# Attention phase: the low half of the context split moves from the vector engine to the pool engine, through an SBUF copy made by the scalar engine

A Trainium2 kernel in raw Bass, reviewed for correctness before it was run.

## The reference

~~~python
import numpy as np
import jax
import jax.numpy as jnp
def _softmax(x, axis=-1):
    return jax.nn.softmax(x, axis=axis)
def _gelu(x):
    return jax.nn.gelu(x, approximate=True)
def _silu(x):
    return jax.nn.silu(x)
def _sigmoid(x):
    return jax.nn.sigmoid(x)
def _layernorm(x, axis=-1, eps=1e-05):
    m = jnp.mean(x, axis=axis, keepdims=True)
    v = jnp.var(x, axis=axis, keepdims=True)
    return (x - m) / jnp.sqrt(v + eps)
def _scatter_add(tgt, idx, src, axis=0):
    return tgt.at[idx].add(src)
def _segment_sum(src, seg, n):
    return jax.ops.segment_sum(src, seg, n)
kernel_name = 'mk_flamingo_gated_d2_seqx_r4_67c017'
def setup_inputs(seed: int=0):
    np.random.seed(seed)
    _w = jnp.asarray
    def _rec_inputs():
        import jax
        import jax.numpy as jnp
        _rk = jax.random.key(seed)
        x = -0.0002928 + 1 * jax.random.normal(jax.random.fold_in(_rk, 1), (4, 512, 512), jnp.float32)
        _lenS = 512 - jax.random.randint(jax.random.fold_in(_rk, 7), (4,), 0, max(1, 512 // 4) + 1, jnp.int32)
        _lenS2 = 512 - jax.random.randint(jax.random.fold_in(_rk, 8), (4,), 0, max(1, 512 // 4) + 1, jnp.int32)
        _ctx_512P = jax.random.normal(jax.random.fold_in(_rk, 11), (4, 16, 128), jnp.float32)
        _ctx_512c = jax.random.dirichlet(jax.random.fold_in(_rk, 511), 0.3 * jnp.ones((16,), jnp.float32), (4, 512))
        _ctx_512t = jnp.einsum('bsk,bkd->bsd', _ctx_512c, _ctx_512P)
        _ctx_512t = _ctx_512t * jax.lax.rsqrt(jnp.mean(jnp.square(_ctx_512t)) + 1e-12) * 0.953939
        ctx_512 = 0.000227908 + 0.99994 * (_ctx_512t + 0.3 * jax.random.normal(jax.random.fold_in(_rk, 611), (4, 512, 128), jnp.float32))
        _g = jax.random.normal(jax.random.fold_in(_rk, 9001), (2, 2), jnp.float32)
        _g = jnp.sign(_g) * jnp.maximum(jnp.abs(_g), 1.0) + (_g == 0) * 1.0
        g_xattn = _g[0]
        g_ffn = _g[1]
        return (x, ctx_512, g_xattn, g_ffn)
    x, ctx_512, g_xattn, g_ffn = _rec_inputs()
    def _L0_xattn_setup():
        import jax, jax.numpy as jnp
        import numpy as np
        B, S, L = (2, 256, 256)
        DIM_Q, H, K, D_C, D_CQ, R = (512, 16, 128, 128, 384, 64)
        def _rope_tables(length, dim):
            inv = 1.0 / 10000.0 ** (jnp.arange(0, dim, 2, dtype=jnp.float32) / dim)
            f = jnp.arange(length, dtype=jnp.float32)[:, None] * inv[None, :]
            sin = jnp.repeat(jnp.sin(f), 2, axis=-1)
            cos = jnp.repeat(jnp.cos(f), 2, axis=-1)
            return (sin, cos)
        def _rotate_half(x):
            half = x.shape[-1] // 2
            return jnp.concatenate([-x[..., half:], x[..., :half]], axis=-1)
        def _apply_rope(x, sin, cos):
            return x * cos + _rotate_half(x) * sin
        key = jax.random.key(seed)
        ks = jax.random.split(key, 8)
        return {'hidden_q': jax.random.normal(ks[0], (B, S, DIM_Q), jnp.float32), 'kv_c': jax.random.normal(ks[1], (B, L, D_C), jnp.float32), 'Wq': jax.random.normal(ks[2], (H * K, DIM_Q), jnp.float32) / np.sqrt(DIM_Q).astype(np.float32), 'w_kc_q': jax.random.normal(ks[3], (H, K, D_CQ), jnp.float32) / np.sqrt(K).astype(np.float32), 'w_kc_kv': jax.random.normal(ks[4], (H, K, D_C), jnp.float32) / np.sqrt(K).astype(np.float32), 'W_qr': jax.random.normal(ks[5], (H, D_CQ, R), jnp.float32) / np.float32(np.sqrt(D_CQ) * np.sqrt(R)), 'W_kr': jax.random.normal(ks[6], (H, D_C, R), jnp.float32) / np.sqrt(D_C).astype(np.float32), 'Wo': jax.random.normal(ks[7], (DIM_Q, H * K), jnp.float32) / np.sqrt(H * K).astype(np.float32)}
    _L0_xattn_all = _L0_xattn_setup()
    _L0_xattn_in = {k: v for k, v in _L0_xattn_all.items() if k in ('Wq', 'w_kc_q', 'w_kc_kv', 'W_qr', 'W_kr', 'Wo')}
    del _L0_xattn_all
    def _L0_ffn_setup():
        import jax, jax.numpy as jnp
        import numpy as np
        HIDDEN = 512
        INTER = 1376
        LUT_SIZE = 16
        def _ghost_linear(x, idx, lut):
            w = lut[idx]
            return jnp.einsum('bsh,oh->bso', x, w)
        key = jax.random.key(seed)
        k_x, k_lut, k_g, k_u, k_d = jax.random.split(key, 5)
        x = jax.random.normal(k_x, (2, 1024, HIDDEN), dtype=jnp.float32)
        lut = jax.random.normal(k_lut, (LUT_SIZE,), dtype=jnp.float32) * 0.02
        gate_idx = jax.random.randint(k_g, (INTER, HIDDEN), 0, LUT_SIZE, dtype=jnp.int32)
        up_idx = jax.random.randint(k_u, (INTER, HIDDEN), 0, LUT_SIZE, dtype=jnp.int32)
        down_idx = jax.random.randint(k_d, (HIDDEN, INTER), 0, LUT_SIZE, dtype=jnp.int32)
        return {'x': x, 'lut': lut, 'gate_idx': gate_idx, 'up_idx': up_idx, 'down_idx': down_idx}
    _L0_ffn_all = _L0_ffn_setup()
    _L0_ffn_in = {k: v for k, v in _L0_ffn_all.items() if k in ('lut', 'gate_idx', 'up_idx', 'down_idx')}
    del _L0_ffn_all
    def _L1_xattn_setup():
        import jax, jax.numpy as jnp
        import numpy as np
        B, N, D = (16, 512, 128)
        H = 4
        TOP_K_RATIO = 0.3
        key = jax.random.key(seed)
        k1, k2, k3, k4 = jax.random.split(key, 4)
        h = jax.random.normal(k1, (B, N, D), dtype=jnp.float32)
        adj_raw = jax.random.uniform(k2, (B, N, N), dtype=jnp.float32)
        lim = 1.0 / np.sqrt(D)
        Wq = jax.random.uniform(k3, (D, D), minval=-lim, maxval=lim, dtype=jnp.float32)
        Wk = jax.random.uniform(k4, (D, D), minval=-lim, maxval=lim, dtype=jnp.float32)
        gamma_raw = jnp.float32(-0.85)
        return {'h': h, 'adj_raw': adj_raw, 'Wq': Wq, 'Wk': Wk, 'gamma_raw': gamma_raw}
    _L1_xattn_all = _L1_xattn_setup()
    _L1_xattn_in = {k: v for k, v in _L1_xattn_all.items() if k in ('Wq', 'Wk', 'gamma_raw')}
    del _L1_xattn_all
    def _L1_ffn_setup():
        import jax, jax.numpy as jnp
        import numpy as np
        B, S, D = (2, 512, 512)
        F = 256
        E = 64
        K = 8
        C = 256
        NORM_TOPK = False
        def _moe(x, gate_w, w_gate, w_up, w_down):
            b, s, d = x.shape
            T = b * s
            x2 = x.reshape(T, d)
            logits = x2 @ gate_w.T
            probs = jax.nn.softmax(logits.astype(jnp.float32), axis=-1)
            top_w, top_i = jax.lax.top_k(probs, K)
            if NORM_TOPK:
                top_w = top_w / jnp.sum(top_w, axis=-1, keepdims=True)
            top_w = top_w.astype(x.dtype)
            flat_e = top_i.reshape(-1)
            flat_w = top_w.reshape(-1)
            tok = jnp.arange(T * K) // K
            onehot = jax.nn.one_hot(flat_e, E, dtype=jnp.int32)
            pos = jnp.sum(jnp.cumsum(onehot, axis=0) * onehot, axis=-1) - 1
            valid = pos < C
            loc = flat_e * C + jnp.minimum(pos, C - 1)
            flat_w = jnp.where(valid, flat_w, 0.0)
            safe_loc = jnp.where(valid, loc, E * C)
            xg = jnp.zeros((E * C + 1, d), dtype=x.dtype).at[safe_loc].set(x2[tok])[:E * C]
            xg = xg.reshape(E, C, d)
            h = jax.nn.silu(jnp.einsum('ecd,edf->ecf', xg, w_gate)) * jnp.einsum('ecd,edf->ecf', xg, w_up)
            y = jnp.einsum('ecf,efd->ecd', h, w_down).reshape(E * C, d)
            y_tok = y[loc] * flat_w[:, None]
            out = jnp.zeros((T, d), dtype=x.dtype).at[tok].add(y_tok)
            return out.reshape(b, s, d)
        key = jax.random.key(seed)
        ks = jax.random.split(key, 5)
        scale = 0.02
        return {'hidden_states': jax.random.normal(ks[0], (B, S, D), dtype=jnp.float32), 'gate_w': jax.random.normal(ks[1], (E, D), dtype=jnp.float32) * scale, 'w_gate': jax.random.normal(ks[2], (E, D, F), dtype=jnp.float32) * scale, 'w_up': jax.random.normal(ks[3], (E, D, F), dtype=jnp.float32) * scale, 'w_down': jax.random.normal(ks[4], (E, F, D), dtype=jnp.float32) * scale}
    _L1_ffn_all = _L1_ffn_setup()
    _L1_ffn_in = {k: v for k, v in _L1_ffn_all.items() if k in ('gate_w', 'w_gate', 'w_up', 'w_down')}
    del _L1_ffn_all
    return {'x': x, 'ctx_512': ctx_512, 'g_xattn': g_xattn, 'g_ffn': g_ffn, 'L0_xattn_Wq': _L0_xattn_in['Wq'], 'L0_xattn_w_kc_q': _L0_xattn_in['w_kc_q'], 'L0_xattn_w_kc_kv': _L0_xattn_in['w_kc_kv'], 'L0_xattn_W_qr': _L0_xattn_in['W_qr'], 'L0_xattn_W_kr': _L0_xattn_in['W_kr'], 'L0_xattn_Wo': _L0_xattn_in['Wo'], 'L0_ffn_lut': _L0_ffn_in['lut'], 'L0_ffn_gate_idx': _L0_ffn_in['gate_idx'], 'L0_ffn_up_idx': _L0_ffn_in['up_idx'], 'L0_ffn_down_idx': _L0_ffn_in['down_idx'], 'L1_xattn_Wq': _L1_xattn_in['Wq'], 'L1_xattn_Wk': _L1_xattn_in['Wk'], 'L1_xattn_gamma_raw': _L1_xattn_in['gamma_raw'], 'L1_ffn_gate_w': _L1_ffn_in['gate_w'], 'L1_ffn_w_gate': _L1_ffn_in['w_gate'], 'L1_ffn_w_up': _L1_ffn_in['w_up'], 'L1_ffn_w_down': _L1_ffn_in['w_down']}
def reference(x, ctx_512, g_xattn, g_ffn, L0_xattn_Wq, L0_xattn_w_kc_q, L0_xattn_w_kc_kv, L0_xattn_W_qr, L0_xattn_W_kr, L0_xattn_Wo, L0_ffn_lut, L0_ffn_gate_idx, L0_ffn_up_idx, L0_ffn_down_idx, L1_xattn_Wq, L1_xattn_Wk, L1_xattn_gamma_raw, L1_ffn_gate_w, L1_ffn_w_gate, L1_ffn_w_up, L1_ffn_w_down):
    import jax
    import jax.numpy as jnp
    def _L0_xattn_ref(hidden_q, kv_c, Wq, w_kc_q, w_kc_kv, W_qr, W_kr, Wo):
        import jax, jax.numpy as jnp
        import numpy as np
        B, S, L = (2, 256, 256)
        DIM_Q, H, K, D_C, D_CQ, R = (512, 16, 128, 128, 384, 64)
        def _rope_tables(length, dim):
            inv = 1.0 / 10000.0 ** (jnp.arange(0, dim, 2, dtype=jnp.float32) / dim)
            f = jnp.arange(length, dtype=jnp.float32)[:, None] * inv[None, :]
            sin = jnp.repeat(jnp.sin(f), 2, axis=-1)
            cos = jnp.repeat(jnp.cos(f), 2, axis=-1)
            return (sin, cos)
        def _rotate_half(x):
            half = x.shape[-1] // 2
            return jnp.concatenate([-x[..., half:], x[..., :half]], axis=-1)
        def _apply_rope(x, sin, cos):
            return x * cos + _rotate_half(x) * sin
        Bv, Sv, _ = hidden_q.shape
        _, Lv, _ = kv_c.shape
        q_hk = (hidden_q @ Wq.T).reshape(Bv, Sv, H, K)
        q_big = jnp.einsum('bshk,hkq->bshq', q_hk, w_kc_q)
        sin_q, cos_q = _rope_tables(Sv, D_CQ)
        q_big = _apply_rope(q_big, sin_q[None, :, None, :], cos_q[None, :, None, :])
        sin_k, cos_k = _rope_tables(Lv, D_C)
        kv_r = _apply_rope(kv_c, sin_k[None], cos_k[None])
        q_r = jnp.einsum('bshq,hqr->bhsr', q_big, W_qr)
        k_r = jnp.einsum('bld,hdr->bhlr', kv_r, W_kr)
        scores = jnp.einsum('bhsr,bhlr->bhsl', q_r, k_r)
        attn = jax.nn.softmax(scores, axis=-1)
        ctx_c = jnp.einsum('bhsl,bld->bhsd', attn, kv_r)
        ctx_lat = jnp.einsum('bhsd,hkd->bhsk', ctx_c, w_kc_kv)
        ctx = ctx_lat.transpose(0, 2, 1, 3).reshape(Bv, Sv, H * K)
        return ctx @ Wo.T
    def _L0_ffn_ref(x, lut, gate_idx, up_idx, down_idx):
        import jax, jax.numpy as jnp
        import numpy as np
        HIDDEN = 512
        INTER = 1376
        LUT_SIZE = 16
        def _ghost_linear(x, idx, lut):
            w = lut[idx]
            return jnp.einsum('bsh,oh->bso', x, w)
        gate = _ghost_linear(x, gate_idx, lut)
        up = _ghost_linear(x, up_idx, lut)
        h = jax.nn.silu(gate) * up
        return _ghost_linear(h, down_idx, lut)
    def _L1_xattn_ref(h, adj_raw, Wq, Wk, gamma_raw):
        import jax, jax.numpy as jnp
        import numpy as np
        B, N, D = (16, 512, 128)
        H = 4
        TOP_K_RATIO = 0.3
        b, n, dm = h.shape
        d = dm // H
        Q = (h @ Wq.T).reshape(b, n, H, d).transpose(0, 2, 1, 3)
        K = (h @ Wk.T).reshape(b, n, H, d).transpose(0, 2, 1, 3)
        sim = jnp.einsum('bhnd,bhmd->bnm', Q, K) / (jnp.sqrt(jnp.float32(d)) * H)
        k = max(1, int(n * TOP_K_RATIO))
        topk_vals = jax.lax.top_k(sim, k)[0]
        threshold = topk_vals[:, :, -1:]
        sparse_mask = (sim >= threshold).astype(sim.dtype)
        A_learned = jax.nn.sigmoid(sim) * sparse_mask
        A_learned = (A_learned + jnp.swapaxes(A_learned, -1, -2)) * 0.5
        gamma = jax.nn.sigmoid(gamma_raw)
        return (1.0 - gamma) * adj_raw + gamma * A_learned
    def _L1_ffn_ref(hidden_states, gate_w, w_gate, w_up, w_down):
        import jax, jax.numpy as jnp
        import numpy as np
        B, S, D = (2, 512, 512)
        F = 256
        E = 64
        K = 8
        C = 256
        NORM_TOPK = False
        def _moe(x, gate_w, w_gate, w_up, w_down):
            b, s, d = x.shape
            T = b * s
            x2 = x.reshape(T, d)
            logits = x2 @ gate_w.T
            probs = jax.nn.softmax(logits.astype(jnp.float32), axis=-1)
            top_w, top_i = jax.lax.top_k(probs, K)
            if NORM_TOPK:
                top_w = top_w / jnp.sum(top_w, axis=-1, keepdims=True)
            top_w = top_w.astype(x.dtype)
            flat_e = top_i.reshape(-1)
            flat_w = top_w.reshape(-1)
            tok = jnp.arange(T * K) // K
            onehot = jax.nn.one_hot(flat_e, E, dtype=jnp.int32)
            pos = jnp.sum(jnp.cumsum(onehot, axis=0) * onehot, axis=-1) - 1
            valid = pos < C
            loc = flat_e * C + jnp.minimum(pos, C - 1)
            flat_w = jnp.where(valid, flat_w, 0.0)
            safe_loc = jnp.where(valid, loc, E * C)
            xg = jnp.zeros((E * C + 1, d), dtype=x.dtype).at[safe_loc].set(x2[tok])[:E * C]
            xg = xg.reshape(E, C, d)
            h = jax.nn.silu(jnp.einsum('ecd,edf->ecf', xg, w_gate)) * jnp.einsum('ecd,edf->ecf', xg, w_up)
            y = jnp.einsum('ecf,efd->ecd', h, w_down).reshape(E * C, d)
            y_tok = y[loc] * flat_w[:, None]
            out = jnp.zeros((T, d), dtype=x.dtype).at[tok].add(y_tok)
            return out.reshape(b, s, d)
        return _moe(hidden_states, gate_w, w_gate, w_up, w_down)
    x = x + jnp.tanh(g_xattn[0]) * _L0_xattn_ref(_layernorm(x, axis=-1), ctx_512, L0_xattn_Wq, L0_xattn_w_kc_q, L0_xattn_w_kc_kv, L0_xattn_W_qr, L0_xattn_W_kr, L0_xattn_Wo)
    x = x + jnp.tanh(g_ffn[0]) * _L0_ffn_ref(_layernorm(x, axis=-1), L0_ffn_lut, L0_ffn_gate_idx, L0_ffn_up_idx, L0_ffn_down_idx)
    x = x + jnp.tanh(g_xattn[1]) * _L1_xattn_ref(ctx_512, _layernorm(x, axis=-1), L1_xattn_Wq, L1_xattn_Wk, L1_xattn_gamma_raw)
    x = x + jnp.tanh(g_ffn[1]) * _L1_ffn_ref(_layernorm(x, axis=-1), L1_ffn_gate_w, L1_ffn_w_gate, L1_ffn_w_up, L1_ffn_w_down)
    return x
_drawn_inputs = setup_inputs
def setup_inputs(seed=0):
    import zlib
    import numpy as np
    out = dict(_drawn_inputs(seed))
    spreads = {'g_ffn': (-1.0, 0.6)}
    factors = {'L1_ffn_gate_w': 5.178,
     'L1_ffn_w_gate': 4.015,
     'L1_ffn_w_up': 3.955,
     'L1_ffn_w_down': 3.897}
    for name, (base, spread) in spreads.items():
        noise = np.random.default_rng([zlib.crc32(name.encode()), seed]).standard_normal(out[name].shape)
        drawn = base * np.exp(spread * noise) if base else spread * noise
        out[name] = jnp.asarray(drawn.astype(out[name].dtype))
    for name, factor in factors.items():
        out[name] = (out[name] * factor).astype(out[name].dtype)
    return out
~~~

## The kernel before

This version passed the check below.

Parts that the change does not touch are left out, as marked.

~~~python
from contextlib import ExitStack
import numpy as np
import concourse.bass as bass
from concourse import mybir
ALU = mybir.AluOpType
ACT = mybir.ActivationFunctionType
F32 = mybir.dt.float32
F32R = mybir.dt.float32r
BF16 = mybir.dt.bfloat16
I32 = mybir.dt.int32
U32 = mybir.dt.uint32
AX = mybir.AxisListType.X
P = 128
BATCH, SEQ, DIM = 4, 512, 512
T = BATCH * SEQ
TILES = T // P
KT = DIM // P
SEQ_T = SEQ // P
HEADS, HK, D_C, D_CQ, ROT = 16, 128, 128, 384, 64
QT = D_CQ // P
UNITS = HEADS * BATCH
INTER = 1376
FT = (INTER + P - 1) // P
LUT = 16
PICKS = 4
GU_W = 2 * KT * P
F_W = GU_W + DIM
LUT_W = FT * F_W
LUT_CHUNK = LUT_W // HEADS
TOP = int(SEQ * 0.3)
ROUNDS = (TOP - 1) // 8
AFF_SCALE = 1.0 / (float(np.sqrt(np.float32(32))) * 4)
EXPERTS, CHOSEN, CAP, FE = 64, 8, 256, 256
FET = FE // P
HALVES = CAP // P
EPS = 1e-5
LOWEST = -3.0e38
# ... lines 38 to 56 left out
def scoped(nc, stack):
    def sb(name, shape, dt=F32):
        return stack.enter_context(nc.sbuf_tensor(name, shape, dt))
    def banks(name, n):
        return [stack.enter_context(nc.psum_tensor(f"{name}{i}", [P, 512], F32)) for i in range(n)]
    def sem(name):
        return stack.enter_context(nc.semaphore(name))
# ... lines 64 to 81 left out
def phase_prepare(nc, a, x_sb, xT, kvT, kv, ident, g):
    with ExitStack() as stack:
        sb, banks, sem = scoped(nc, stack)
        GROUP = HEADS // BATCH
# ... lines 86 to 137 left out
        def _(sp):
# ... lines 139 to 143 left out
            for dst, src in ((ttab, a["ttab"]), (stab, a["stab"]),
                             (tok, a["ctx"].rearrange("(i p) d -> p i d", p=P))):
                sp.dma_start(dst, src).then_inc(s_kv, 16)
            for src, dst in ((a["g_xattn"], g["raw"][:, 0:2]), (a["g_ffn"], g["raw"][:, 2:4]),
# ... lines 148 to 210 left out
        def _(act):
# ... lines 212 to 216 left out
            for k in range(2 * BATCH):
                act.wait_ge(s_qk, k + 1)
                n, dst = k // 2, (qaT, kaT)[k % 2]
                act.activation(dst[:, n * SEQ:(n + 1) * SEQ], ps[4 + k % 4][:, :], ACT.Copy).then_inc(s_qkc, 1)
            act.wait_ge(s_gate, 64)
            act.activation(g["th"][:, 0:4], g["raw"][:, 0:4], ACT.Tanh).then_inc(s_tanh, 1)
            act.activation(g["th"][:, 4:5], g["raw"][:, 4:5], ACT.Tanh, scale=0.5).then_inc(s_tanh, 1)
            act.wait_ge(s_tanh, 2)
            for n in range(BATCH):
                for h in range(n * GROUP, (n + 1) * GROUP):
                    act.wait_ge(s_fold, 2 * h + 1)
                    act.activation(w1[:, h, :], ps[2 * (h % 2)][:, 0:D_CQ], ACT.Copy).then_inc(s_foldc, 1)
                    act.wait_ge(s_fold, 2 * h + 2)
                    act.activation(w2[:, h, :], ps[2 * (h % 2) + 1][:, :], ACT.Copy, scale=g["th"][:, 0:1])\
                        .then_inc(s_foldc, 1)
                    act.wait_ge(s_aff, h + 1)
                    if h >= 2:
                        act.wait_ge(s_affo[h % 2], 16 * (h // 2))
                    act.activation(affo[:, h % 2, :], ps[4 + h % 2][:, :], ACT.Copy).then_inc(s_affc, 1)
                for t in range(n * SEQ_T, (n + 1) * SEQ_T):
                    act.wait_ge(s_tr, t + 1)
                    act.activation(xT[:, :, t * P:(t + 1) * P],
                                   ps[6 + t % 2][:, :].rearrange("p (k c) -> p k c", k=KT), ACT.Copy)\
                        .then_inc(s_out, 1)
        @block.vector
        def _(dve):
# ... lines 243 to 253 left out
            dve.wait_ge(s_rope, 3)
            dve.tensor_tensor(kvT[:, 1, :], swapped[:, :], kvT[:, 0, :], ALU.subtract).then_inc(s_rope, 1)
            H = D_C // 2
            dve.wait_ge(s_kv, 48)
# ... lines 258 to 266 left out
            for b in range(BATCH):
# ... lines 268 to 274 left out
                for t in range(lo, lo + SEQ_T):
                    if t >= 4:
                        dve.wait_ge(s_tr, t - 3)
                    dve.tensor_scalar(xn[:, t % 4, :], x_sb[:, t, :], mv[:, t, 0:1], rstd[:, t:t + 1],
                                      ALU.subtract, ALU.mult).then_inc(s_xn, 1)
            ch = Chain(dve, s_gsm)
            dve.wait_ge(s_tanh, 2)
            ch.link(dve.tensor_scalar(g["tmp"][:, 0:1], g["th"][:, 4:5], 0.5, 0.5, ALU.mult, ALU.add))
            ch.link(dve.tensor_scalar(g["tmp"][:, 1:2], g["tmp"][:, 0:1], -1.0, 1.0, ALU.mult, ALU.add))
            ch.add(dve.tensor_tensor(g["mix"][:, 0:1], g["tmp"][:, 1:2], g["th"][:, 1:2], ALU.mult))
            ch.link(dve.tensor_tensor(g["tmp"][:, 2:3], g["tmp"][:, 0:1], g["th"][:, 1:2], ALU.mult))
            ch.add(dve.tensor_scalar(g["mix"][:, 1:2], g["tmp"][:, 2:3], 0.25, None, ALU.mult))
def phase_attention(nc, a, x_sb, xT, kvT, kv, ident, g):
    with ExitStack() as stack:
        sb, banks, sem = scoped(nc, stack)
        rot = sb("rot", [P, 2 * QT, SEQ])
        wq = sb("wq", [P, KT, HK])
        wc_raw = sb("wc_raw", [P, 4 * P])
        w2_raw = sb("w2_raw", [P, DIM])
        wc = sb("wc", [P, 2, 4 * P], F32R)
        w1 = sb("w1", [P, D_CQ])
        w2 = sb("w2", [P, 2, DIM], F32R)
        qT = sb("qT", [P, 2, SEQ], F32R)
        prod = sb("prod", [P, 6, SEQ])
        qrot = sb("qrot", [P, QT, SEQ])
        qp = sb("qp", [P, 2, SEQ], F32R)
        attn = sb("attn", [P, 2, SEQ_T, SEQ])
        attnT = sb("attnT", [P, SEQ_T, SEQ])
        ctx = sb("ctx", [P, 2, SEQ], F32R)
        nmax = sb("nmax", [P, 2, SEQ_T])
        esum = sb("esum", [P, 2, SEQ_T])
        rsum = sb("rsum", [P, 2, SEQ_T])
        aff = sb("affin", [P, SEQ])
        left = sb("left", [P, SEQ])
        tanh = sb("tanh", [P, SEQ])
        kept = sb("kept", [P, SEQ])
        top8 = sb("top8", [P, 8])
        idx = sb("idx", [P, LUT_CHUNK], I32)
        pick = sb("pick", [P, PICKS, LUT_CHUNK])
        wsum = sb("wsum", [P, LUT_CHUNK])
        ps_q, = banks("ps_q", 1)
        ps_r = banks("ps_r", 2)
        ps_s = banks("ps_s", 2)
        ps_t = banks("ps_t", 3)
        out_bank = (ps_t[2], ps_t[0], ps_t[1], ps_q)
        names = """rot_in
            wq_in wc_in w1_in w2_in aff_in idx_in
            q_full ab_full cc_full qp_full s_full t_full ctx_full o_full
            q_evac qp_evac exp_done t_evac ctx_evac tanh_done
            max_done a_mul b_mul cc_mul c_add o_add recip topk kept_made picked
            ab_add pick_added aff_out w_out
            wc_hi wc_lo w2_hi w2_lo q_lo qp_lo ctx_lo""".split()
        s = {n: sem("a_" + n) for n in names}
        block = stack.enter_context(nc.Block())
        TOPK_OPS = 2 * ROUNDS + 2
        SHARES = (((0, 0), (0, 6)), ((0, 1), (6, 10)), ((1, 2), (10, 11))), \
                 (((2, 4), (11, 15)), ((4, 7), (15, 19)), ((7, 7), (19, 21))), \
                 (((7, 9), (21, 25)), ((9, 12), (25, 29)), ((12, 12), (29, 31))), \
                 (((12, 14), (31, 35)), ((14, 16), (35, 39)), ((16, 16), (39, 2 * ROUNDS + 3)))
        def loop(eng, body):
            body(0)
            with eng.Fori(1, HEADS - 1) as i:
                body(i)
            body(HEADS - 1)
        @block.sync
        def _(sp):
            def load(dst, src, h, what):
                sp.dma_start(dst, src[bass.ds(h, 1), :, :].rearrange("o p n -> p (o n)"))\
                    .then_inc(s[what], 16)
            wq_f = wq[:, :, :].rearrange("p k n -> p (k n)")
            def weights(h):
                need(sp, s["q_full"], h * 4)
                load(wq_f, a["wq"], h, "wq_in")
                need(sp, s["wc_hi"], h)
                need(sp, s["wc_lo"], h)
                load(wc_raw[:, :], a["wc"], h, "wc_in")
                if isinstance(h, int) and h == 0:
                    sp.dma_start(rot[:, :, :], a["rot"]).then_inc(s["rot_in"], 16)
                need(sp, s["w2_hi"], h)
                need(sp, s["w2_lo"], h)
                load(w2_raw[:, :], a["w2"], h, "w2_in")
                need(sp, s["qp_full"], h * 4)
# ... lines 357 to 366 left out
        def _(pool):
            def ab_add(u):
                pool.wait_ge(s["b_mul"], u + 1)
                need(pool, s["qp_full"], u)
                for t in range(2):
                    pool.tensor_tensor(qrot[:, t, :], prod[:, 2 * t, :], prod[:, 2 * t + 1, :], ALU.add)\
                        .then_inc(s["ab_add"], 1)
            def c_add(u):
                pool.wait_ge(s["cc_mul"], u + 1)
                pool.tensor_tensor(qrot[:, 2, :], prod[:, 4, :], prod[:, 5, :], ALU.add).then_inc(s["c_add"], 1)
            def pick_add(h, k):
                pool.wait_ge(s["picked"], h * LUT + k + 1)
                if k == 0:
                    need(pool, s["w_out"], h * 16)
                    stand(pool)
                    pool.tensor_copy(wsum[:, :], pick[:, 0, :]).then_inc(s["pick_added"], 1)
                else:
                    pool.wait_ge(s["pick_added"], h * LUT + k)
                    pool.tensor_tensor(wsum[:, :], wsum[:, :], pick[:, k % PICKS, :], ALU.add)\
                        .then_inc(s["pick_added"], 1)
            def low_part(w, raw, name, h):
                pool.wait_ge(s[name + "_in"], h * 16 + 16)
                pool.wait_ge(s[name + "_hi"], h + 1)
                pool.tensor_tensor(w[:, 1, :], raw[:, :], w[:, 0, :], ALU.subtract).then_inc(s[name + "_lo"], 1)
            low_part(wc, wc_raw, "wc", 0)
            ab_add(0)
            c_add(0)
            def body(h):
                for b in range(BATCH):
                    u = h * 4 + b
                    if b == 1:
                        low_part(w2, w2_raw, "w2", h)
                    if b == 3 and not (isinstance(h, int) and h == HEADS - 1):
                        low_part(wc, wc_raw, "wc", h + 1)
                    (k0, _), (_, k1) = SHARES[b][0][0], SHARES[b][2][0]
                    for k in range(k0, min(k1, k0 + 4)):
                        pick_add(h, k)
                    if not (isinstance(h, int) and u == UNITS - 1):
                        ab_add(u + 1)
                        c_add(u + 1)
                    for k in range(k0 + 4, k1):
                        pick_add(h, k)
            loop(pool, body)
        @block.scalar
        def _(act):
            def evac_q(u):
                act.wait_ge(s["q_full"], u + 1)
                need(act, s["cc_full"], u * 2)
                act.activation(qT[:, 0, :], ps_q[:, :], ACT.Copy).then_inc(s["q_evac"], 1)
            def evac_qp(u):
                act.wait_ge(s["qp_full"], u + 1)
                act.activation(qp[:, 0, :], ps_q[:, :], ACT.Copy).then_inc(s["qp_evac"], 1)
            def exps(u, b, js):
                for j in js:
                    act.wait_ge(s["max_done"], u * 4 + j + 1)
                    if j == 0:
                        need(act, s["t_full"], u * 4 - 4)
                    act.activation(attn[:, b % 2, j, :], ps_s[j % 2][:, :], ACT.Exp, bias=nmax[:, b % 2, j:j + 1],
                                   accum_out=esum[:, b % 2, j:j + 1]).then_inc(s["exp_done"], 1)
            def evac_back(u):
                for j in range(SEQ_T):
                    act.wait_ge(s["t_full"], u * 4 + j + 1)
                    if j == 0:
                        need(act, s["ctx_full"], u)
                    act.activation(attnT[:, :, j * P:(j + 1) * P],
                                   ps_t[j % 3][:, :].rearrange("p (l c) -> p l c", l=SEQ_T), ACT.Copy)\
                        .then_inc(s["t_evac"], 1)
            def evac_ctx(u):
                act.wait_ge(s["ctx_full"], u + 1)
                need(act, s["o_full"], u * 4)
                act.activation(ctx[:, 0, :], ps_t[1][:, :], ACT.Copy).then_inc(s["ctx_evac"], 1)
            def store(h):
                act.wait_ge(s["kept_made"], h + 1)
                act.dma_start(a["kept"][bass.ds(h, 1), :, :].rearrange("o p n -> p (o n)"), kept[:, :])\
                    .then_inc(s["aff_out"], 16)
                act.wait_ge(s["pick_added"], h * LUT + LUT)
                act.dma_start(a["lutw"][:, bass.ds(h * LUT_CHUNK, LUT_CHUNK)], wsum[:, :])\
                    .then_inc(s["w_out"], 16)
            def high_part(w, raw, name, h, last_read, n):
                act.wait_ge(s[name + "_in"], h * 16 + 16)
                need(act, s[last_read], n)
                act.activation(w[:, 0, :], raw[:, :], ACT.Copy).then_inc(s[name + "_hi"], 1)
            high_part(wc, wc_raw, "wc", 0, "cc_full", 0)
            evac_q(0)
            def body(h):
                for b in range(BATCH):
                    u = h * 4 + b
                    first = isinstance(h, int) and u == 0
                    last = isinstance(h, int) and u == UNITS - 1
                    if b == 1:
                        high_part(w2, w2_raw, "w2", h, "o_full", h * 16)
                    if b == 3 and not last:
                        high_part(wc, wc_raw, "wc", h + 1, "cc_full", h * 8 + 8)
                    if not first:
                        evac_back(u - 1)
                    evac_qp(u)
                    if not first:
                        evac_ctx(u - 1)
                    exps(u, b, (0, 1))
# ... lines 466 to 475 left out
            loop(act, body)
            evac_back(UNITS - 1)
            evac_ctx(UNITS - 1)
            act.wait_ge(s["aff_out"], 16 * HEADS)
            act.wait_ge(s["w_out"], 16 * HEADS)
        @block.tensor
        def _(pe):
# ... lines 483 to 490 left out
            def latent(u, b, h, which, rs=(0, 1)):
                if which == 0 and 0 in rs:
                    if b == 0:
                        pe.wait_ge(s["wc_hi"], h + 1)
                        pe.wait_ge(s["wc_lo"], h + 1)
                    pe.wait_ge(s["q_evac"], u + 1)
                    need(pe, s["cc_mul"], u)
                for r in rs:
                    if which == 1:
                        pe.wait_ge(s["a_mul" if r == 0 else "b_mul"], u + 1)
                    c = (2 * which + r) * P
                    low = (lambda: pe.wait_ge(s["q_lo"], u + 1)) if which == 0 and r == 0 else None
                    mm = split_product(pe, ps_r[r][:, :], (wc[:, 0, c:c + P], wc[:, 1, c:c + P]),
                                       (qT[:, 0, :], qT[:, 1, :]), True, True, low)
                    mm.then_inc(s["ab_full" if which == 0 else "cc_full"], 1)
            def query(u, b, h):
                if b == 0:
                    pe.wait_ge(s["w1_in"], h * 16 + 16)
                need(pe, s["o_add"], u * 4 - 4)
                for t in range(QT):
                    if t < 2:
                        pe.wait_ge(s["ab_add"], u * 2 + t + 1)
                    else:
                        pe.wait_ge(s["c_add"], u + 1)
                    mm = pe.matmul(ps_q[:, :], w1[:, t * P:(t + 1) * P], qrot[:, t, :],
                                   start=(t == 0), stop=(t == QT - 1))
                mm.then_inc(s["qp_full"], 1)
            def scores(u, b, j):
                if j == 0:
                    pe.wait_ge(s["qp_lo"], u + 1)
                need(pe, s["exp_done"], u * 4 + j - 1)
                q, k = slice(j * P, (j + 1) * P), slice(b * SEQ, (b + 1) * SEQ)
                split_product(pe, ps_s[j % 2][:, :], (qp[:, 0, q], qp[:, 1, q]), (kvT[:, 0, k], kvT[:, 1, k]),
                              True, True).then_inc(s["s_full"], 1)
            def turn(u, b, j):
                pe.wait_ge(s["exp_done"], u * 4 + j + 1)
                if j < 3:
                    need(pe, s["o_add"], u * 4 - 4 + (2, 3, 1)[j])
                else:
                    pe.wait_ge(s["t_evac"], u * 4 + 1)
                for l in range(SEQ_T):
                    tr = pe.transpose(ps_t[j % 3][:, l * P:(l + 1) * P], attn[:, b % 2, j, l * P:(l + 1) * P],
                                      ident[:, :])
                tr.then_inc(s["t_full"], 1)
            def context(u, b):
                pe.wait_ge(s["t_evac"], u * 4 + 4)
                for l in range(SEQ_T):
                    mm = pe.matmul(ps_t[1][:, :], kv[:, b * SEQ_T + l, :], attnT[:, l, :],
                                   start=(l == 0), stop=(l == SEQ_T - 1))
                mm.then_inc(s["ctx_full"], 1)
            def output(u, b, h, j):
                if j == 0:
                    if b == 0:
                        pe.wait_ge(s["w2_hi"], h + 1)
                        pe.wait_ge(s["w2_lo"], h + 1)
                    pe.wait_ge(s["ctx_lo"], u + 1)
                q = slice(j * P, (j + 1) * P)
                split_product(pe, out_bank[j][:, :], (ctx[:, 0, q], ctx[:, 1, q]), (w2[:, 0, :], w2[:, 1, :]),
                              True, True)\
                    .then_inc(s["o_full"], 1)
            q_heads(0, 0, 0)
            latent(0, 0, 0, 0)
            latent(0, 0, 0, 1)
            def body(h):
                for b in range(BATCH):
                    u = h * 4 + b
                    first = isinstance(h, int) and u == 0
                    last = isinstance(h, int) and u == UNITS - 1
                    pb, ph = (b - 1) % 4, h if b else h - 1
                    nb, nh = (b + 1) % 4, h if b < 3 else h + 1
                    if not first:
                        for j in range(SEQ_T):
                            turn(u - 1, pb, j)
                    query(u, b, h)
                    if not first:
                        context(u - 1, pb)
                    scores(u, b, 0)
                    scores(u, b, 1)
                    if not last:
                        q_heads(u + 1, nb, nh)
                    scores(u, b, 2)
                    if not first:
                        output(u - 1, pb, ph, 0)
                    if not last:
                        latent(u + 1, nb, nh, 0)
                    scores(u, b, 3)
                    if not first:
                        output(u - 1, pb, ph, 1)
                        output(u - 1, pb, ph, 2)
                    if not last:
                        latent(u + 1, nb, nh, 1, (0,))
                    if not first:
                        output(u - 1, pb, ph, 3)
                    if not last:
                        latent(u + 1, nb, nh, 1, (1,))
            loop(pe, body)
            for j in range(SEQ_T):
                turn(UNITS - 1, 3, j)
            context(UNITS - 1, 3)
            for j in range(SEQ_T):
                output(UNITS - 1, 3, HEADS - 1, j)
        @block.vector
        def _(dve):
            def rope_ab(u, r):
                dve.wait_ge(s["ab_full"], u * 2 + r + 1)
                need(dve, s["ab_add"], u * 2)
                for t, tab in (((0, 0), (3, QT + 1)), ((1, QT), (2, 1)))[r]:
                    ins = dve.tensor_tensor(prod[:, t, :], ps_r[r][:, :], rot[:, tab, :], ALU.mult)
                ins.then_inc(s["a_mul" if r == 0 else "b_mul"], 1)
            def rope_c(u, ts):
                need(dve, s["c_add"], u)
# ... lines 602 to 611 left out
            def add_out(u, b, js):
                dve.wait_ge(s["recip"], u + 1)
                for j in js:
                    dve.wait_ge(s["o_full"], u * 4 + j + 1)
                    need(dve, s["o_add"], u * 4 - 12 + j)
                    xt = x_sb[:, b * SEQ_T + j, :]
                    dve.scalar_tensor_tensor(xt, out_bank[j][:, :], rsum[:, b % 2, j:j + 1], xt, ALU.mult, ALU.add)\
                        .then_inc(s["o_add"], 1)
            def sums(u, b):
                dve.wait_ge(s["exp_done"], u * 4 + 4)
                dve.reciprocal(rsum[:, b % 2, :], esum[:, b % 2, :]).then_inc(s["recip"], 1)
            def topk(h, n):
                base = h * TOPK_OPS
                src = aff if n < 2 else left
                if n == 0:
                    dve.wait_ge(s["aff_in"], h * 16 + 16)
# ... lines 628 to 636 left out
                elif n == 2 * ROUNDS + 1:
                    k = TOP - 8 * ROUNDS - 1
                    dve.tensor_scalar(left[:, :], aff[:, :], top8[:, k:k + 1], None, ALU.is_ge)\
                        .then_inc(s["topk"], 1)
                else:
                    dve.wait_ge(s["topk"], base + TOPK_OPS)
                    dve.wait_ge(s["tanh_done"], h + 1)
# ... lines 644 to 652 left out
            def background(h, share):
                (k, k_end), (n, n_end) = share
                while k < k_end or n < n_end:
                    if n < n_end:
                        topk(h, n)
                        n += 1
                    if k < k_end:
                        pick_entry(h, k)
                        k += 1
            def low_part(pair, ps, name, u):
                dve.wait_ge(s[name + "_evac"], u + 1)
                dve.tensor_tensor(pair[:, 1, :], ps[:, :], pair[:, 0, :], ALU.subtract).then_inc(s[name + "_lo"], 1)
            low_part(qT, ps_q, "q", 0)
            dve.wait_ge(s["rot_in"], 16)
            rope_ab(0, 0)
            rope_ab(0, 1)
            rope_c(0, (0, 1))
            def body(h):
                for b in range(BATCH):
                    u = h * 4 + b
                    first = isinstance(h, int) and u == 0
                    last = isinstance(h, int) and u == UNITS - 1
                    background(h, SHARES[b][0])
                    low_part(qp, ps_q, "qp", u)
                    background(h, SHARES[b][1])
                    if not first:
                        low_part(ctx, ps_t[1], "ctx", u - 1)
                    maxes(u, b, (0, 1))
                    background(h, SHARES[b][2])
                    if not last:
                        low_part(qT, ps_q, "q", u + 1)
                    maxes(u, b, (2,))
                    if not last:
                        rope_ab(u + 1, 0)
                    maxes(u, b, (3,))
                    if not last:
                        rope_ab(u + 1, 1)
                    sums(u, b)
                    if not first:
                        add_out(u - 1, (b - 1) % 4, (0, 1, 2))
                    if not last:
                        rope_c(u + 1, (0,))
                    if not first:
                        add_out(u - 1, (b - 1) % 4, (3,))
                    if not last:
                        rope_c(u + 1, (1,))
            loop(dve, body)
            low_part(ctx, ps_t[1], "ctx", UNITS - 1)
            add_out(UNITS - 1, 3, range(4))
def phase_swiglu_mix(nc, a, x_sb, ident, g, r):
    with ExitStack() as stack:
        sb, banks, sem = scoped(nc, stack)
        lw = sb("lw", [P, FT, F_W])
        xT = sb("xT2", [P, 2, KT, SEQ], F32R)
        gu = sb("gu", [P, 2, 2, GU_W], F32R)
        dn = sb("dn", [P, 2, 2, DIM], F32R)
        hcut = sb("hcut2", [P, 2, 2, SEQ], F32R)
        th = sb("th2", [P, SEQ])
        u = sb("u2", [P, SEQ])
        h = sb("h2", [P, SEQ])
        xn = sb("xn2", [P, SEQ_T, DIM])
        stats = sb("stats2", [P, SEQ_T, 6])
        mv = sb("mv2", [P, SEQ_T, 2])
        ve = sb("ve2", [P, SEQ_T])
        half = sb("half2", [P, SEQ_T])
        rstd = sb("rstd2", [P, SEQ_T])
        kept = sb("kept_m", [P, SEQ_T, SEQ])
        stats3 = sb("stats3", [P, SEQ_T, 6])
        mv3 = sb("mv3", [P, SEQ_T, 2])
        ve3 = sb("ve3", [P, SEQ_T])
        rstd3 = sb("rstd3", [P, SEQ_T])
        scl = sb("scl", [P, SEQ_T])
# ... lines 725 to 751 left out
        s = {n: sem("f_" + n) for n in """half ch var rstd xn_made xt_full xt_evac x_lo gu_hi gu_lo d_hi d_lo
            g_full u_full tanh_done u_made h_made h_hi h_lo down o_add
            kept_in gw_in const a_full a_used m_var m_rstd m_ch x_new m_xn xn_out acc_out m_xt_full m_xt_evac
            l_full nmax prob_done selb_made p_full routed""".split()}
        block = stack.enter_context(nc.Block())
        STATS = 2 * SEQ_T
# ... lines 758 to 762 left out
        def last(b):
            return isinstance(b, int) and b == BATCH - 1
        @block.sync
        def _(sp):
# ... lines 767 to 786 left out
        def _(pe):
            def turn(b, js):
                for j in js:
                    pe.wait_ge(s["xn_made"], b * SEQ_T + j + 1)
                    need(pe, s["routed"] if j < 2 else s["h_made"], b - 1 if j < 2 else b * FT)
                    for k in range(KT):
                        tr = pe.transpose(ps_x[j][:, k * P:(k + 1) * P], xn[:, j, k * P:(k + 1) * P], ident[:, :])
# ... lines 794 to 806 left out
            def down(b, f):
# ... lines 808 to 810 left out
                if f == 0:
                    need(pe, s["o_add"], b * SEQ_T)
                for j in range(SEQ_T):
                    q = slice(j * P, (j + 1) * P)
# ... lines 815 to 825 left out
            def turn_mixed(m, js):
                for j in js:
                    pe.wait_ge(s["m_xn"], m * SEQ_T + j + 1)
                    if j < 2:
                        pe.wait_ge(s["a_used"], m * SEQ_T + j + 3)
                    else:
                        pe.wait_ge(s["m_xt_evac"], m * SEQ_T + j - 1)
                    for k in range(KT):
# ... lines 834 to 854 left out
            def body(b):
                mix = not (isinstance(b, int) and b == 0)
                for f in range(FT):
                    gate_up(b, f)
# ... lines 859 to 884 left out
        def _(act):
            def high_gu(b, f):
# ... lines 887 to 889 left out
                need(act, s["u_full"], n if f == 0 else n - 1)
                act.activation(gu[:, f % 2, 0, :], lw[:, f, 0:GU_W], ACT.Copy).then_inc(s["gu_hi"], 1)
            def high_d(b, f):
                n = b * FT + f
                need(act, s["down"], n if f == 0 else n - 1)
                act.activation(dn[:, f % 2, 0, :], lw[:, f, GU_W:], ACT.Copy).then_inc(s["d_hi"], 1)
            def evac_x(b):
                for j in range(SEQ_T):
# ... lines 898 to 904 left out
            def evac_mixed(m, js):
                for j in js:
                    act.wait_ge(s["m_xt_full"], m * SEQ_T + j + 1)
                    act.activation(xnT[:, j, :], ps_m[j % 2][:, :], ACT.Copy).then_inc(s["m_xt_evac"], 1)
            def exps(m):
                act.wait_ge(s["nmax"], m + 1)
# ... lines 911 to 913 left out
            def body(b):
                mix = not (isinstance(b, int) and b == 0)
                for f in range(FT):
# ... lines 917 to 928 left out
                    need(act, s["down"], n if f == 0 else n - 1)
                    act.activation(hcut[:, f % 2, 0, :], h[:, :], ACT.Copy).then_inc(s["h_hi"], 1)
                    if mix and f == 7:
                        evac_mixed(b - 1, (0, 1))
# ... lines 933 to 986 left out
        def _(dve):
# ... lines 988 to 993 left out
            def normed(b):
# ... lines 995 to 997 left out
                for j in range(SEQ_T):
                    dve.tensor_scalar(xn[:, j, :], x_tile(b, j), mv[:, j, 0:1], rstd[:, j:j + 1],
                                      ALU.subtract, ALU.mult).then_inc(s["xn_made"], 1)
            def low_x(b):
                for j in range(SEQ_T):
                    dve.wait_ge(s["xt_evac"], b * SEQ_T + j + 1)
                    part = slice(j * P, (j + 1) * P)
                    dve.tensor_tensor(xT[:, 1, :, part], ps_x[j][:, :].rearrange("p (k c) -> p k c", k=KT),
                                      xT[:, 0, :, part], ALU.subtract).then_inc(s["x_lo"], 1)
            variance(0)
            normed(0)
# ... lines 1009 to 1022 left out
            def mixing(m, step):
                tiles = [x_tile(m, j) for j in range(SEQ_T)]
                if step == 0:
                    dve.wait_ge(s["o_add"], m * SEQ_T + SEQ_T)
                    stand(dve)
                    ch = chain(m, 0)
# ... lines 1029 to 1054 left out
                if step == 6:
# ... lines 1056 to 1058 left out
                    for j in range(SEQ_T):
                        dve.tensor_scalar(xn[:, j, :], tiles[j], mv3[:, j, 0:1], rstd3[:, j:j + 1],
                                          ALU.subtract, ALU.mult).then_inc(s["m_xn"], 1)
            def routing(m, step):
                if step == 8:
# ... lines 1064 to 1106 left out
            def body(b):
# ... lines 1108 to 1131 left out
                for j in range(SEQ_T):
                    dve.scalar_tensor_tensor(x_tile(b, j), ps_o[j][:, :], g["th"][:, 2:3], x_tile(b, j),
                                             ALU.mult, ALU.add).then_inc(s["o_add"], 1)
            loop(dve, body)
            for step in range(FT):
                mixing(BATCH - 1, step)
                routing(BATCH - 1, step)
def phase_experts(nc, a, ident, g, r):
    with ExitStack() as stack:
        sb, banks, sem = scoped(nc, stack)
        GROUP = 4
# ... lines 1143 to 1195 left out
        def _(pool):
# ... lines 1197 to 1216 left out
            def scatter(i, q, back):
# ... lines 1218 to 1222 left out
                for n in range(HALVES):
                    pool.indirect_dma_start(a["acc"][:, :], bass.IndirectOffsetOnAxis(ap=dst_row[:, qq, n:n + 1], axis=0),
                                            y[:, qq % 2, n, :], None, compute_op=ALU.add)\
                        .then_inc(s["scat"], 16)
            def low_part(w, i, q, ahead):
                e, k = i * GROUP + q + ahead, (q + ahead) % 2
                pool.wait_ge(s[w + "_hi"], e + 1)
# ... lines 1230 to 1247 left out
        def _(pe):
# ... lines 1249 to 1265 left out
            def gate_up(i, q):
# ... lines 1267 to 1269 left out
                for w, ps in (("g", ps_g), ("u", ps_u)):
                    pe.wait_ge(s[w + "_lo"], e + 1)
                    for f in range(FET):
                        for c in range(KT):
                            cols = slice(c * FE + f * P, c * FE + (f + 1) * P)
                            low = (lambda: pe.wait_ge(s["x_lo"], e + 1)) if w == "g" and f == c == 0 else None
                            mm = split_product(pe, ps[:, f * CAP:(f + 1) * CAP],
                                               (cut[w][:, k, 0, cols], cut[w][:, k, 1, cols]),
# ... lines 1278 to 1310 left out
        def _(act):
            def evac_x(i, q, ahead):
                e = i * GROUP + q + ahead
                for n in range(HALVES):
                    act.wait_ge(s["xt_full"], e * 2 + n + 1)
                    act.activation(xgT[:, 0, :, n * P:(n + 1) * P], ps_x[n][:, :].rearrange("p (k c) -> p k c", k=KT),
                                   ACT.Copy).then_inc(s["xt_evac"], 1)
            def high_part(w, i, q, ahead):
                e, k = i * GROUP + q + ahead, (q + ahead) % 2
                act.wait_ge(s_w[k], count2(i, q, ahead) * 48)
                need(act, s["y_full"], e * 2 - 2)
                act.activation(cut[w][:, k, 0, :], raw[w][:, k, :], ACT.Copy).then_inc(s[w + "_hi"], 1)
            for w in "gud":
                high_part(w, 0, 0, 0)
            evac_x(0, 0, 0)
            def body(i):
                for q in range(GROUP):
# ... lines 1328 to 1338 left out
                    need(act, s["y_full"], e * 2)
                    act.activation(hcut[:, 0, :], hT[:, :], ACT.Copy).then_inc(s["h_hi"], 1)
                    if ahead:
                        evac_x(i, q, 1)
# ... lines 1343 to 1349 left out
        def _(dve):
# ... lines 1351 to 1362 left out
            PER = 5
# ... lines 1364 to 1404 left out
            def body(i):
                for q in range(GROUP):
# ... lines 1407 to 1416 left out
                    dve.wait_ge(s["h_hi"], e + 1)
                    dve.tensor_tensor(hcut[:, 1, :], hT[:, :], hcut[:, 0, :], ALU.subtract).then_inc(s["h_lo"], 1)
                    if not (last_group(i) and q == GROUP - 1):
                        low_part_x(i, q, 1)
# ... lines 1421 to 1424 left out
def build(nc, a):
    with ExitStack() as stack:
        def sb(name, shape, dt=F32):
            return stack.enter_context(nc.sbuf_tensor(name, shape, dt))
# ... lines 1429 to 1431 left out
        with nc.semaphore("s_ident") as s_ident, nc.Block() as block:
# ... lines 1433 to 1438 left out
        with nc.sbuf_tensor("x_sb", [P, TILES, DIM], F32) as x_sb:
            with nc.sbuf_tensor("xT", [P, KT, T], F32) as xT:
                with nc.sbuf_tensor("kvT", [P, 2, T], F32R) as kvT, nc.sbuf_tensor("kv", [P, TILES, D_C], F32) as kv:
                    phase_prepare(nc, a, x_sb, xT, kvT, kv, ident, g)
                    phase_attention(nc, a, x_sb, xT, kvT, kv, ident, g)
            with nc.sbuf_tensor("place", [P, TILES, EXPERTS], F32) as place, \
                    nc.sbuf_tensor("parts", [P, TILES, 3, EXPERTS], BF16) as parts:
# ... lines 1446 to 1466 left out
def kernel(**inputs):
# ... lines 1468 to 1494 left out
    a = {k[3:]: nc.dram_tensor(k, x.shape, mybir.dt.from_np(x.dtype), kind="ExternalInput").ap()
         for k, x in arrays.items()}
    for name, shape in (("w1", (HEADS, P, D_CQ)), ("w2", (HEADS, P, DIM)), ("aff", (TILES, P, SEQ)),
                        ("kept", (TILES, P, SEQ)), ("lutw", (P, LUT_W)), ("xn", (T, DIM))):
        a[name] = nc.dram_tensor("via_" + name, shape, F32).ap()
    a["acc"] = nc.dram_tensor("out", (T + CAP, DIM), F32, kind="ExternalOutput").ap()
# ... lines 1501 to 1504 left out
~~~

## The change

The attention phase splits each unit's context into a rounded high part and a low remainder for the split-precision output product. The vector engine used to form the remainder straight from PSUM. The scalar engine now also copies the raw context into a new SBUF buffer `ctx_raw`, and the pool engine subtracts from there, which takes one full-width operation per unit off the vector engine. Because `ctx_lo` no longer comes from the vector engine, the tensor engine gets its own wait on `o_add` before the fourth output tile.

~~~diff
--- before.py
+++ after.py
@@ -299,8 +299,9 @@
         qrot = sb("qrot", [P, QT, SEQ])
         qp = sb("qp", [P, 2, SEQ], F32R)
         attn = sb("attn", [P, 2, SEQ_T, SEQ])
         attnT = sb("attnT", [P, SEQ_T, SEQ])
+        ctx_raw = sb("ctx_raw", [P, SEQ])
         ctx = sb("ctx", [P, 2, SEQ], F32R)
         nmax = sb("nmax", [P, 2, SEQ_T])
         esum = sb("esum", [P, 2, SEQ_T])
         rsum = sb("rsum", [P, 2, SEQ_T])
@@ -322,9 +323,9 @@
             q_full ab_full cc_full qp_full s_full t_full ctx_full o_full
             q_evac qp_evac exp_done t_evac ctx_evac tanh_done
             max_done a_mul b_mul cc_mul c_add o_add recip topk kept_made picked
             ab_add pick_added aff_out w_out
-            wc_hi wc_lo w2_hi w2_lo q_lo qp_lo ctx_lo""".split()
+            wc_hi wc_lo w2_hi w2_lo q_lo qp_lo ctx_lo ctx_copied""".split()
         s = {n: sem("a_" + n) for n in names}
         block = stack.enter_context(nc.Block())
         TOPK_OPS = 2 * ROUNDS + 2
         SHARES = (((0, 0), (0, 6)), ((0, 1), (6, 10)), ((1, 2), (10, 11))), \
@@ -387,8 +388,12 @@
             def low_part(w, raw, name, h):
                 pool.wait_ge(s[name + "_in"], h * 16 + 16)
                 pool.wait_ge(s[name + "_hi"], h + 1)
                 pool.tensor_tensor(w[:, 1, :], raw[:, :], w[:, 0, :], ALU.subtract).then_inc(s[name + "_lo"], 1)
+            def ctx_low(u):
+                pool.wait_ge(s["ctx_evac"], u + 1)
+                pool.wait_ge(s["ctx_copied"], u + 1)
+                pool.tensor_tensor(ctx[:, 1, :], ctx_raw[:, :], ctx[:, 0, :], ALU.subtract).then_inc(s["ctx_lo"], 1)
             low_part(wc, wc_raw, "wc", 0)
             ab_add(0)
             c_add(0)
             def body(h):
@@ -398,16 +403,22 @@
                         low_part(w2, w2_raw, "w2", h)
                     if b == 3 and not (isinstance(h, int) and h == HEADS - 1):
                         low_part(wc, wc_raw, "wc", h + 1)
                     (k0, _), (_, k1) = SHARES[b][0][0], SHARES[b][2][0]
-                    for k in range(k0, min(k1, k0 + 4)):
+                    between = k0 if b == 0 else k0 + 2
+                    for k in range(k0, between):
+                        pick_add(h, k)
+                    if not (isinstance(h, int) and u == 0):
+                        ctx_low(u - 1)
+                    for k in range(between, min(k1, k0 + 4)):
                         pick_add(h, k)
                     if not (isinstance(h, int) and u == UNITS - 1):
                         ab_add(u + 1)
                         c_add(u + 1)
                     for k in range(k0 + 4, k1):
                         pick_add(h, k)
             loop(pool, body)
+            ctx_low(UNITS - 1)
         @block.scalar
         def _(act):
             def evac_q(u):
                 act.wait_ge(s["q_full"], u + 1)
@@ -433,8 +444,9 @@
                         .then_inc(s["t_evac"], 1)
             def evac_ctx(u):
                 act.wait_ge(s["ctx_full"], u + 1)
                 need(act, s["o_full"], u * 4)
+                act.activation(ctx_raw[:, :], ps_t[1][:, :], ACT.Copy).then_inc(s["ctx_copied"], 1)
                 act.activation(ctx[:, 0, :], ps_t[1][:, :], ACT.Copy).then_inc(s["ctx_evac"], 1)
             def store(h):
                 act.wait_ge(s["kept_made"], h + 1)
                 act.dma_start(a["kept"][bass.ds(h, 1), :, :].rearrange("o p n -> p (o n)"), kept[:, :])\
@@ -543,8 +555,10 @@
                     if b == 0:
                         pe.wait_ge(s["w2_hi"], h + 1)
                         pe.wait_ge(s["w2_lo"], h + 1)
                     pe.wait_ge(s["ctx_lo"], u + 1)
+                if j == 3:
+                    need(pe, s["o_add"], u * 4)
                 q = slice(j * P, (j + 1) * P)
                 split_product(pe, out_bank[j][:, :], (ctx[:, 0, q], ctx[:, 1, q]), (w2[:, 0, :], w2[:, 1, :]),
                               True, True)\
                     .then_inc(s["o_full"], 1)
@@ -674,10 +688,8 @@
                     last = isinstance(h, int) and u == UNITS - 1
                     background(h, SHARES[b][0])
                     low_part(qp, ps_q, "qp", u)
                     background(h, SHARES[b][1])
-                    if not first:
-                        low_part(ctx, ps_t[1], "ctx", u - 1)
                     maxes(u, b, (0, 1))
                     background(h, SHARES[b][2])
                     if not last:
                         low_part(qT, ps_q, "q", u + 1)
@@ -696,9 +708,8 @@
                         add_out(u - 1, (b - 1) % 4, (3,))
                     if not last:
                         rope_c(u + 1, (1,))
             loop(dve, body)
-            low_part(ctx, ps_t[1], "ctx", UNITS - 1)
             add_out(UNITS - 1, 3, range(4))
 def phase_swiglu_mix(nc, a, x_sb, ident, g, r):
     with ExitStack() as stack:
         sb, banks, sem = scoped(nc, stack)
~~~

## The check

The check is the build for the chip, then a run in the instruction-level simulator with its race detector on. The run must end, and the outputs must be finite and agree with the reference within bounds. The ways it can end:

A. it passes
B. a data race: two accesses to the same memory (SBUF, PSUM or DRAM) that nothing orders, a PSUM bank conflict among them
C. a semaphore race: a wait that different increments can meet, or an increment or clear that is not ordered with a wait and can change what the wait sees
D. deadlock or hang: instructions wait on each other for ever, whether the build finds the cycle, the simulator stops, or the run times out
E. NaN or inf turns up in an output or on the way
F. wrong values: finite, but they differ from the reference by more than the check allows
G. a read of memory that was never written or still holds another tile's data, or an access out of bounds
H. the build refuses the kernel: no space, an operand or instruction that the hardware rules do not allow, or a check of the builder such as low-precision accumulation
I. the chip stops the program with an error

## The review, before the run

**`ctx_raw` and `ctx` (SBUF).**
- The scalar engine writes both in `evac_ctx(u)`, after `need(act, s["o_full"], u * 4)`. The pool engine reads both after waiting for `ctx_evac` and `ctx_copied` to reach `u + 1`.
- Reuse: `o_full >= 4u` means all outputs of unit u-1 have completed. The first of them waited for `ctx_lo >= u`, so the pool's read of unit u-1 is over before either buffer is overwritten.
- `ctx[:, 1, :]` is rewritten only after `ctx_evac`, which lies behind the same `o_full`, so the tensor engine's earlier reads are over.

**Bank `ps_t[1]`.** It holds turn 1, the context and output 2. Both remaining context readers are scalar activations. Output 2 follows `ctx_lo`, which follows both activations. GpSimd cannot access PSUM (Trainium skill, PSUM page); the new pool operation has only SBUF operands.

**Order formerly carried by the vector queue.** This deserves the least trust. The old `ctx_lo(u)` also told the tensor engine that the preceding `add_out` calls were over.
- In steady state, output 3 of unit u-1 writes `ps_q`. `query(u)` has already waited for `o_add >= 4u-4`, which covers every add through unit u-2. `latent(u+1, …, 0)` has waited for `q_evac` and `q_lo`.
- In the last body there is no `q_heads`, but `scores` waits for `qp_lo`, so the readers of `qp` in `ps_q` are finished.
- In the tail no `query` stands between output(62,3) and output(63,3), both in `ps_q`. The new `need(pe, s["o_add"], u * 4)` asks for 252, which is exactly every add through unit 62.
- Tail outputs 0, 1 and 2 use `ps_t[2]`, `ps_t[0]` and `ps_t[1]`. `turn(63, …)` has already asked for 249, 250 and 251 on those banks.
- The new wait adds no cycle: in steady state its value is already met by `query`.

**Vector engine's own dependencies.** `sums` waits for `exp_done` and `add_out` for `recip` and `o_full`. The other low parts wait for their own evacuations. None relied on the removed wait for `ctx_evac`.

**Deadlock.**
- In body u the pool runs only picks of the first share before `ctx_low(u-1)`: none for b=0, then 2–3, 7–8 and 12–13. The vector engine makes these before `low_part(qp, …)`.
- `ctx_low(u-1)` needs the scalar's `evac_back(u-1)`, `evac_qp(u)` and `evac_ctx(u-1)`. These need `query(u)` and `context(u-1)`, hence `ab_add(u)` and `c_add(u)` from the previous pool body. Nothing waits on later pool work.
- At b=3, `low_part(wc, …, h + 1)` comes first. It needs latents finished at the end of tensor body 4h+2, whose outputs need only `ctx_low(4h+1)`, already issued. At b=1, the w2 part needs outputs of unit 4h-1, also earlier.
- With four pick slots, second-share pick 6 needs pick 2 consumed, which happens before `ctx_low`.

**Counts.** `ctx_copied`, `ctx_evac` and `ctx_lo` each rise once per unit, to 64, each from one engine. The pool skips u=0 and runs units 0–62 in the loop and 63 after it.

**Space.** The new buffer is 2,048 bytes per partition. The outer tensors shown (`x_sb`, `xT`, `kvT`, `kv`), plus `ident` taken as 128 fp32 columns, come to about 90,600 bytes. The attention tensors now come to 119,168, so the total is about 209,800. The Trainium skill's SBUF page gives about 208 KiB usable, 212,992 bytes. About 3 KiB remains for the small gate tensors whose declarations are not shown.

**Dtypes and numerics.** An fp32 copy of fp32 PSUM loses nothing. The pool already subtracts F32R from F32 into F32R in `low_part`. Shapes are all [128, 512], and the high part is rounded as before.

Chances: A 91%, B 3%, C 1%, D 2%, E 0%, F 1%, G 0%, H 2%, I 0%.

Forecast: A.

## The result

The version passed the check.

## An earlier try

An earlier version of this change failed with a data race:

~~~text
PsumBankConflict: PSUM bank conflict (core 0): PE WRITE(ps_q0) and the earlier DVE READ(ps_q0) both use PSUM bank 0, partitions 0-31, and nothing orders them: the earlier instruction is DVE instruction #2077 and engine PE is only synchronized with DVE instructions through #2076. Two engines may not access one 2048-byte PSUM bank within the same 32-partition quadrant at the same time, reads included and whether or not their bytes overlap (here partitions 0-127 on DVE and 0-127 on PE): the bank is one single-ported RAM per partition and the hardware does not arbitrate. On trn2 the NEFF runs to completion and NRT reports TRAINIUM_NC_ERROR_TYPE_PSUM_COLLISION (NRT_EXEC_COMPLETED_WITH_ERR, code 1004), a colliding read can return corrupted data and a colliding Activation or DVE write is mostly dropped; measured for every pairing of a PE write, an Activation read or write and a DVE read or write in one block, clean across quadrants and across banks. Order the two with a semaphore wait, or put them on different banks. (neuron-cc's scheduler fences such pairs, in a pass concourse does not run; Tile serializes the accesses to each PSUM bank.)
[cut]
~~~

From that version to this one:

~~~diff
--- before.py
+++ after.py
@@ -550,18 +550,20 @@
                     mm = pe.matmul(ps_t[1][:, :], kv[:, b * SEQ_T + l, :], attnT[:, l, :],
                                    start=(l == 0), stop=(l == SEQ_T - 1))
                 mm.then_inc(s["ctx_full"], 1)
             def output(u, b, h, j):
                 if j == 0:
                     if b == 0:
                         pe.wait_ge(s["w2_hi"], h + 1)
                         pe.wait_ge(s["w2_lo"], h + 1)
                     pe.wait_ge(s["ctx_lo"], u + 1)
+                if j == 3:
+                    need(pe, s["o_add"], u * 4)
                 q = slice(j * P, (j + 1) * P)
                 split_product(pe, out_bank[j][:, :], (ctx[:, 0, q], ctx[:, 1, q]), (w2[:, 0, :], w2[:, 1, :]),
                               True, True)\
                     .then_inc(s["o_full"], 1)
             q_heads(0, 0, 0)
             latent(0, 0, 0, 0)
             latent(0, 0, 0, 1)
             def body(h):
                 for b in range(BATCH):
~~~

## Which parts matter

Each of these was run through the same check:

- the change without its part at lines 410 to 437 (from `@block.scalar`) of the kernel before: deadlocked ("DeadlockException: Deadlock detected! / simulate(): machine quiescent with 15 timeline(s) still parked — deadlock: /   core 0 I-10272: parked on SemWait { wait: SyncWait { sync_type: semaphore, id: 139, ant_name: Some("a_q_full"), wait_mode: sem_ge_reg, wait_value: None, wait_reg: Some("SP_tmp_708") }, receive_overhead_ns: 0 }")

## Why

**The wait before output 3.** In the old kernel `ctx_lo` came from the vector engine. After its loop that engine ran `low_part(ctx, ps_t[1], "ctx", UNITS - 1)`, behind `add_out(62, …)` on the same queue. So `pe.wait_ge(s["ctx_lo"], u + 1)` also told the tensor engine that those adds had read their banks. With `ctx_lo` raised by the pool engine, that side effect is gone.

In a loop body, output 3 of unit u-1 asks for `o_add >= 4(u-1)`. `query(u)` has already asked for the same number with `need(pe, s["o_add"], u * 4 - 4)`, so there the new line adds nothing. It adds something only in the tail:
- The last `query` (u=63) covers 248. The tail's `turn(63, …)` asks for 250, 251 and 249.
- `add_out(62, (3,))` reads `ps_q` and raises the count to 252.
- `output(63, …, 3)` writes `ps_q`, and the new `need(pe, s["o_add"], u * 4)` asks for 252.

The earlier try decides this place. It differs by these two lines only, and it stopped on "PE WRITE(ps_q0) and the earlier DVE READ(ps_q0)". As the wait is redundant everywhere else, the conflict belongs to the tail. That DVE instruction #2077 is this add cannot be counted out, because parts of the vector program are left out.

The wait closes no cycle. `add_out(62, (3,))` needs output 3 of unit 62, which the tensor engine issues in its last body, before the tail.

**The other output banks.** Outputs 0, 1 and 2 use `ps_t[2]`, `ps_t[0]` and `ps_t[1]`. `turn` asks for the matching `o_add` before it reuses each bank, in the tail as well.

**`ctx_raw` and `ctx`.** The scalar engine rewrites `ctx_raw` and `ctx[:, 0, :]` after `need(act, s["o_full"], u * 4)`. Those outputs waited for `ctx_lo` of unit u-1, so the pool has finished reading. `output(u, …, 2)` overwrites `ps_t[1]` only behind `ctx_lo`, and `ctx_low` waits for both copies out of that bank.

**The place of `ctx_low` in the pool program.** In body u, `ctx_low(u - 1)` stands before `ab_add(u + 1)`. On the tensor engine, `output(u - 1, …, 0)` stands before `latent(u + 1, …, 0)`. With `ctx_low` after `ab_add`, the pool would wait for `b_mul`, the vector engine for `ab_full`, and the tensor engine, still at the output, for `ctx_lo`: a cycle. Not run.

**The left-out part.** The run without the part from `@block.scalar` deadlocked. By its line numbers the part holds the `ctx_copied` copy and probably the tail call `ctx_low(UNITS - 1)`. Without the copy nothing raises `ctx_copied`:
- The pool first meets that wait in body u=1, in `ctx_low(0)`.
- The tensor engine in body u=1 runs `q_heads(2, …)`, which brings `q_full` to 3, then stops at output 0 of unit 0, waiting for `ctx_lo`.
- The sync engine's `weights(1)` needs `q_full >= 4`, behind that output in tensor order.

This agrees with the printed register wait on `a_q_full`, though its value is not printed.

**Not settled.** No run isolates the tail call, the need for both pool waits, or the choice of `between`. No run shows whether the move saves time.

## On a chip

The earlier try's tail conflict on `ps_q` could be a real fault on a chip, if the two accesses overlap in time: the Trainium skill's PSUM page says that the hardware does not arbitrate bank collisions and that semaphore increments attached to engine instructions fire on completion, which is how this kernel orders the bank. Nothing shown compares a chip's F32R rounding, in the scalar copy and the pool subtraction, with the simulator's. Nothing shown measures the gain in speed.

## The review in hindsight

The forecast was right, and the deciding step was asking what `ctx_lo` used to imply. "In the tail no `query` stands between output(62,3) and output(63,3), both in `ps_q`" names the very place where the earlier try stopped. The number 252 against the 251 already covered shows why the new line is both needed and enough for that bank.

There are two small gaps. "The new wait adds no cycle: in steady state its value is already met by `query`" argues only for the loop, yet the tail is the one place where the wait can block. Closing it takes one more step: `add_out(62, (3,))` depends on output 3 of unit 62, which precedes the tail in tensor order. And "Nothing waits on later pool work" is stated without setting `ctx_low(u-1)` against `ab_add(u+1)`, an order on which freedom from deadlock rests. Both points hold in the code.

## What to carry to other kernels

When an operation moves to another engine, list what its semaphore also implied about earlier work on the old engine's queue, and find a separate wait for each such order. Do this for the epilogue as well as the loop: here the loop was covered by waits in `query` and `turn`, and the earlier try raced on a bank that only the epilogue left uncovered. A wait on a new semaphore needs its increment in the same change; without the scalar engine's part this kernel deadlocked, and the printed waiter was a wait on `a_q_full`, a semaphore the change does not touch.
